# A change to a kernel

A Trainium2 kernel in raw Bass. Each change is traced through the code before it is run; then its result is given, and at the end why.

## The inputs

The reference program's inputs, by name, type and shape:

~~~text
x: float32 [4, 256, 256]
ctx_512: float32 [4, 256, 64]
L0_attn_W_DKV_w: float32 [64, 256]
L0_attn_W_DKV_b: float32 [64]
L0_attn_W_UK_w: float32 [2048, 64]
L0_attn_W_UK_b: float32 [2048]
L0_attn_W_UV_w: float32 [2048, 64]
L0_attn_W_UV_b: float32 [2048]
L0_attn_W_KR_w: float32 [64, 128]
L0_attn_W_KR_b: float32 [64]
L0_attn_W_DQ_w: float32 [192, 256]
L0_attn_W_DQ_b: float32 [192]
L0_attn_W_UQ_w: float32 [2048, 192]
L0_attn_W_UQ_b: float32 [2048]
L0_attn_W_QR_w: float32 [64, 128]
L0_attn_W_QR_b: float32 [64]
L0_attn_W_O_w: float32 [256, 2048]
L0_attn_W_O_b: float32 [256]
L0_xattn_W_k: float32 [64, 64]
L0_xattn_b_k: float32 [64]
L0_xattn_ln_gamma: float32 [256]
L0_xattn_ln_beta: float32 [256]
L0_ffn_w_router: float32 [256]
L0_ffn_wq: float32 [256, 2048]
L0_ffn_bq: float32 [2048]
L0_ffn_wk: float32 [256, 1024]
L0_ffn_bk: float32 [1024]
L0_ffn_wv: float32 [256, 1024]
L0_ffn_bv: float32 [1024]
L0_ffn_wo: float32 [2048, 256]
L0_ffn_w_gate: float32 [256, 1024]
L0_ffn_w_up: float32 [256, 1024]
L0_ffn_w_down: float32 [1024, 256]
L0_ffn_ln1_w: float32 [256]
L0_ffn_ln2_w: float32 [256]
L1_attn_w_qkv: float32 [768, 256]
L1_attn_b_qkv: float32 [768]
L1_attn_w_out: float32 [256, 256]
L1_attn_b_out: float32 [256]
L1_xattn_Wq: float32 [256, 256]
L1_xattn_Wkv_expand: float32 [512, 64]
L1_xattn_Wout: float32 [256, 256]
L1_ffn_gate_weight: float32 [28, 256]
L1_ffn_w_gate: float32 [28, 256, 176]
L1_ffn_w_up: float32 [28, 256, 176]
L1_ffn_w_down: float32 [28, 176, 256]
~~~

## The kernel

This version passes the check below. Parts that the changes do not touch are left out, as marked.

~~~python
from contextlib import ExitStack
import numpy as np
import concourse.bass as bass
from concourse import mybir
F32 = mybir.dt.float32
BF16 = mybir.dt.bfloat16
F32R = mybir.dt.float32r
ALU = mybir.AluOpType
ACT = mybir.ActivationFunctionType
X = mybir.AxisListType.X
NEG = -1.0e30
NCH = 39
class Queue:
# ... lines 14 to 20 left out
    def wait(self, toks):
# ... lines 22 to 25 left out
        for s, v in need.values():
            self.seen[s.name] = v
            self.ops.append(lambda e, s=s, v=v: e.wait_ge(s, v))
    def add(self, fn, toks=(), inc=True):
        self.wait(toks)
# ... lines 31 to 33 left out
        if inc:
            self.n += 1
            self.ops.append(lambda e, fn=fn: fn(e).then_inc(self.sem, 1))
# ... lines 37 to 45 left out
class DmaSem:
# ... lines 47 to 49 left out
    def load(self, q, out, in_, toks=()):
        q.wait(toks)
        self.n += 16
        q.ops.append(lambda e: e.dma_start(out, in_).then_inc(self.sem, 16))
        return (self.sem, self.n)
    def all(self):
        return (self.sem, self.n)
def tt(q, out, a, b, op, w=()):
    return q.add(lambda e: e.tensor_tensor(out, a, b, op), w)
def tsc(q, out, a, s1, s2, op0, op1=None, w=()):
    if op1 is None:
        return q.add(lambda e: e.tensor_scalar(out, a, s1, None, op0), w)
    return q.add(lambda e: e.tensor_scalar(out, a, s1, s2, op0, op1), w)
def stt(q, out, a, s, b, op0, op1, w=()):
    return q.add(lambda e: e.scalar_tensor_tensor(out=out, in0=a, scalar=s, in1=b, op0=op0, op1=op1), w)
def red(q, out, a, op, w=()):
    return q.add(lambda e: e.tensor_reduce(out, a, X, op), w)
def cp(q, out, a, w=()):
    return q.add(lambda e: e.tensor_copy(out, a), w)
def rec(q, out, a, w=()):
    return q.add(lambda e: e.reciprocal(out, a), w)
def act(q, out, a, func, w=(), bias=0.0, scale=1.0, accum=None):
    if accum is not None:
        return q.add(lambda e: e.activation(out, a, func, bias=bias, scale=scale, accum_out=accum), w)
    return q.add(lambda e: e.activation(out, a, func, bias=bias, scale=scale), w)
def acopy(q, out, a, w=()):
    return q.add(lambda e: e.activation(out, a, ACT.Copy), w)
def mm(q, out, l, r, start, stop, w=(), inc=False):
    q.k += l.dtype == F32
    return q.add(lambda e: e.matmul(out, l, r, start=start, stop=stop, skip_group_check=True), w, inc)
def tr(q, out, a, ident, w=(), inc=False):
    return q.add(lambda e: e.transpose(out, a, ident), w, inc)
def program(nc, D, out, debug=None):
    ctx = ExitStack()
    with ctx:
        def sb(name, shape, dt=F32):
            return ctx.enter_context(nc.sbuf_tensor(name, shape, dt))
        def sem(name):
            return ctx.enter_context(nc.semaphore(name))
        PE, V, A, G, SP = [Queue(sem("q_" + n), n == "pool") for n in ("pe", "dve", "act", "pool", "sp")]
        B = [ctx.enter_context(nc.psum_tensor(f"B{i}", [128, 512], F32)) for i in range(8)]
        free = [[] for _ in range(8)]
        x = sb("x", [128, 8, 256])
        xh = sb("xh", [128, 8, 256])
        xT = sb("xT", [128, 2, 1024])
        ctxT = sb("ctxT", [65, 1024])
        ident = sb("ident", [128, 128])
        utri = sb("utri", [128, 128])
        iota1 = sb("iota1", [128, 128])
        identb = sb("identb", [128, 128], BF16)
# ... lines 100 to 106 left out
        R1 = sb("R1", [128, 9248])
        R2 = sb("R2", [128, 13120])
        def view(R, off, *shape, parts=128):
            n = int(np.prod(shape))
            v = R[0:parts, off:off + n]
            if len(shape) == 2:
                v = v.rearrange("p (a b) -> p a b", b=shape[1])
            elif len(shape) == 3:
                v = v.rearrange("p (a b c) -> p a b c", b=shape[1], c=shape[2])
            return v
# ... lines 117 to 125 left out
        def load(group, out_, name, q=None, w=(), src=lambda d: d):
            if group not in dsems:
                dsems[group] = DmaSem(sem("d_" + group))
            return dsems[group].load(q or SP, out_, src(D[name]), w)
        def got(group):
            return dsems[group].all()
        def mark(name):
            MARKS.append((name, {"pe": PE.k, "dve": V.k}))
        def dump(n):
            mark(f"stage {n}")
            if debug:
# ... lines 137 to 139 left out
                t = dsems["dbg"].load(SP, D["dbg"][n], x[:, :, :], toks)
                V.wait([t])
        def barrier():
            toks = [q.now() for q in (PE, V, A, G)]
            for q in (PE, V, A, G, SP):
                q.wait(toks)
# ... lines 146 to 156 left out
        gb = sb("gb", [128, 2, 256])
# ... lines 158 to 174 left out
        load("k", wrb[:, :], "wrb", A)
        load("k", utri[:, :], "utri", A)
        load("k", iota1[:, :], "iota1", A)
# ... lines 178 to 183 stand in the diff
        rope = sb("rope", [128, 2, 128])
        load("f", fgu[:, :, :], "fgu")
        load("f", fwd[:, :, :], "fwd")
        load("f", rope[:, :, :], "rope")
        load("f", bqkv[:, :], "bqkv")
        fg = fgu[:, :, :].rearrange("p a b -> p (a b)")
        w1q = fg[:, 0:1536].rearrange("p (a b) -> p a b", a=2)
        b1q = fg[:, 1536:2304]
        w1o = fg[:, 2304:2816].rearrange("p (a b) -> p a b", a=2)
        b1o = fg[:, 2816:3072]
        xq = sb("xq", [128, 2, 4, 128])
        xk = sb("xk", [64, 4, 128])
        xv = fg[0:64, 3584:3840]
        xo = fg[:, 3072:3584].rearrange("p (a b) -> p a b", a=2)
        gt = sb("gt", [128, 2, 28])
        selm = bqkv[0:84, 0:NCH * 64].bitcast(BF16)
# ... lines 200 to 206 left out
        def ln(t, w, eps=1e-5):
            a = V.add(lambda e: e.bn_stats(st[:, t, :], x[:, t, :]), w)
            a = V.add(lambda e: e.bn_aggr(mv[:, t, :], st[:, t, :]), [a])
            a = tsc(V, rs[:, t:t + 1], mv[:, t, 1:2], eps, None, ALU.add, w=[a])
            a = tt(G, rs[:, t:t + 1], rs[:, t:t + 1], mh[:, 0:1], ALU.pow, [a, t_mh])
            return tsc(V, xh[:, t, :], x[:, t, :], mv[:, t, 0:1], rs[:, t:t + 1], ALU.subtract, ALU.mult, [a])
        def lnx(tiles, w):
            for t in tiles:
                a = V.add(lambda e, t=t: e.bn_stats(st[:, t, :], x[:, t, :]), w)
                a = V.add(lambda e, t=t: e.bn_aggr(mv[:, t, :], st[:, t, :]), [a])
                a = tsc(V, rs[:, t:t + 1], mv[:, t, 1:2], 1e-5, None, ALU.add, w=[a])
                rs_t[t] = tt(G, rs[:, t:t + 1], rs[:, t:t + 1], mh[:, 0:1], ALU.pow, [a, t_mh])
            yield
            for t in tiles:
                xh_t[t] = tsc(V, xh[:, t, :], x[:, t, :], mv[:, t, 0:1], rs[:, t:t + 1], ALU.subtract, ALU.mult, [rs_t[t]])
            yield
        rs_t, xh_t = {}, {}
        def xpose(t, w, bank, eng=None):
# ... lines 225 to 235 left out
        c2 = Carve(R2, 13120)
# ... lines 237 to 252 left out
        O = [c3(2, 128) for _ in range(2)]
# ... lines 254 to 264 left out
        SA = float(128) ** -0.5
# ... lines 266 to 401 left out
        for _ in latents(0, [0, 1, 2, 3, 4, 5]):
# ... lines 403 to 418 left out
        for _ in offsets(0, 3):
# ... lines 420 to 503 left out
        def OP(j):
# ... lines 505 to 512 left out
            if p == 7:
                xv_ = x[:, 2 * b:2 * b + 2, :]
# ... lines 515 to 520 left out
        def tick(n=1):
            for _ in range(n):
                while more and next(more[0], "end") == "end":
                    more.pop(0)
        QP(0)
# ... lines 526 to 541 stand in the diff
                OP(j - 4)
                if (j - 4) % 8 == 7:
                    more.append(x0((j - 4) // 8))
# ... lines 545 to 550 left out
        c2 = Carve(R2, 13120)
# ... lines 552 to 588 left out
        a2 = mm(PE, B[2][:, 4:8], ones[:, :], mT[:, 0, :], False, True, (), True)
# ... lines 590 to 603 left out
        free[3], free[4] = [t_x], [t_cs]
# ... lines 605 to 607 left out
        for hf in range(2):
# ... lines 609 to 642 left out
        for i, (eng, h0, nh) in enumerate(((V, 16, 4), (G, 20, 4), (V, 0, 4), (G, 4, 4), (V, 8, 4), (V, 12, 4))):
# ... lines 644 to 656 left out
        qk_t = {}
        for i, h0 in enumerate([16, 20, 0, 4, 8, 12]):
# ... lines 659 to 665 left out
        SF = float(128) ** -0.5
# ... lines 667 to 710 left out
        for hf in range(2):
# ... lines 712 to 727 left out
        for nm, dst in (("w1q", w1q), ("b1q", b1q), ("w1o", w1o), ("b1o", b1o), ("xv", xv), ("xo", xo)):
# ... lines 729 to 731 left out
        a2 = tt(V, xs1, xs1, xs, ALU.subtract, [t_h, t_x1])
        a = tt(V, xs1, B[6][:, 0:256], xs1, ALU.add, [a, a2])
        a = tsc(V, xs1, xs1, sm[:, 2:3], None, ALU.mult, w=[a, t_gate])
        for b in range(4):
            bk = (0, 2)[b % 2]
            for c in range(2):
                a2 = mm(PE, B[bk][:, c * 256:c * 256 + 256], SelT[:, 2 * b + c, :], xs1, True, True,
                        [a, t_selT] + free[bk], c == 1)
            xv_ = x[:, 2 * b:2 * b + 2, :]
# ... lines 741 to 746 left out
        def over_r1(name, *shape):
            nonlocal r1_at
            t = nc.alloc_sbuf_tensor_at(name, [128, *shape], F32R, offset=r1_at)
# ... lines 750 to 757 stand in the diff
        ul_ = [over_r1(f"ul{i}", 512) for i in range(2)]
        dh_ = [over_r1(f"dh{i}", 256) for i in range(4)]
        dl_ = [over_r1(f"dl{i}", 256) for i in range(4)]
        c2 = Carve(R2, 13120)
# ... lines 762 to 767 stand in the diff
        Sx = [sT(256) for _ in range(2)]
        oa = [sT(256) for _ in range(2)]
        ms = [c2(16) for _ in range(2)]
        oaT = [c2(2, 128) for _ in range(2)]
# ... lines 772 to 858 stand in the diff
                z_t[b] = zsem[b].load(SP, zin[b % 2], src, [w_t[t - 1], w_t[t]] + ([zt_t[b - 2]] if b >= 2 else []))
        def l1a_out(b):
            for q in range(2):
# ... lines 862 to 871 left out
                m = tt(V, x[:, t, :], B[1][:, 256:512], x[:, t, :], ALU.add, [m])
                free[1] = [m]
# ... lines 874 to 892 stand in the diff
        kT_ = [c2(4, 256) for _ in range(2)]
        va = [c2(2, 16, 17) for _ in range(2)]
        Px = [c2(3, 128) for _ in range(4)]
        PTx = [c2(3, 128) for _ in range(4)]
        OxT = c2(4, 256)
        Ox = view(fwd_, 0, 2, 256)
        OTx = view(fwd_, 512, 2, 256)
        mxx = [c2(4) for _ in range(4)]
        rcx = c2(2, 16)
        t_v1 = [G.add(lambda e, s=s: e.memset(va[s][:, :, :, 16:17], 1.0)) for s in range(2)][-1]
        t_ox = G.add(lambda e: e.memset(OxT, 0.0))
        negx3 = sb("negx3", [128, 3, 128], BF16)
        G.add(lambda e: e.memset(negx3[:, 1, :], 0.0))
        G.add(lambda e: e.tensor_copy(negx3[:, 0, :], negm[:, 0, :]), [got("kb")])
        t_ng = G.add(lambda e: e.tensor_copy(negx3[:, 2, :], negm[:, 0, :]))
        negx = negx3[:, :, :]
        pre = {}
        last_S, last_PV, ox_t, on_t, ot_t = {}, {}, {}, {}, {}
# ... lines 911 to 957 stand in the diff
            mm(PE, B[bk][:, 0:384], identb[:, :], negx, True, False, pre[b] + free[bk] + [t_ng])
            mm(PE, B[bk][:, 0:128], Q[:, 0:128], Kk[:, 0:128], False, True)
# ... lines 960 to 968 left out
            a = act(A, Px[m][:, 1:3, :].rearrange("p a b -> p (a b)"), B[bk][:, 128:384], ACT.Exp, (),
                    bias=mxx[m][:, 3:4], scale=SX)
            free[bk] = [a]
            xP[i] = a
# ... lines 973 to 1057 stand in the diff
        m8b = [c2(8) for _ in range(2)]
# ... lines 1059 to 1118 stand in the diff
        rd = [DmaSem(sem(f"ring{i}")) for i in range(NR)]
        steps = [(hf, c) for hf in range(2) for c in range(NCH)]
        ring_t, ring_free = {}, [[] for _ in range(NR)]
        usp, dsp, g_t, h_t, hrd, hp_t, up_pe = {}, {}, {}, {}, {}, {}, {}
        LAG = 2
        def fetch(n):
            if n < len(steps):
                ring_t[n] = rd[n % NR].load(SP, ring[n % NR], D["wmo"][steps[n][1], :, :], ring_free[n % NR])
# ... lines 1127 to 1133 stand in the diff
                a = acopy(A, dh_[d][:, :], r[:, 512:768], [hrd[n - 4]] if n >= 4 else [])
                b = tt(G, dl_[d][:, :], r[:, 512:768], dh_[d][:, :], ALU.subtract, [a])
                dsp[n] = [a, b]
                ring_free[n % NR] = [b]
                fetch(n + NR)
        def three(out_, lh, ll, rh, rl, start, stop, w, inc=False):
            mm(PE, out_, lh, rh, start, False, w)
            mm(PE, out_, lh, rl, False, False)
            return mm(PE, out_, ll, rh, False, stop, (), inc)
        def moe_up(n):
            hf, c = steps[n]
# ... lines 1145 to 1164 stand in the diff
            free[bk[2]] = [t1]
            m = n % 3
            w = [t1] + ([hrd[n - 3]] if n >= 3 else [])
            a1 = acopy(A, hh_[m][:, :], th, w)
            a2 = tt(G, hl_[m][:, :], th, hh_[m][:, :], ALU.subtract, [a1])
# ... lines 1170 to 1172 left out
        def moe_down(n):
            hf, c = steps[n]
# ... lines 1175 to 1178 left out
            for q in range(4):
                qs = slice(q * 128, q * 128 + 128)
                a = three(B[2 + q // 2][:, (q % 2) * 256:(q % 2) * 256 + 256], hh_[m][:, qs], hl_[m][:, qs],
# ... lines 1182 to 1188 stand in the diff
                    b = tt(V, xv_, B[2 + q][:, :].rearrange("p (q n) -> p q n", q=2), xv_, ALU.add, [a])
                    free[2 + q] = [b]
                    outs.append(dsems["out"].load(SP, D["outv"][:, t0:t0 + 2, :], xv_, [b]))
        def moe(hf):
            n0 = hf * NCH
# ... lines 1194 to 1200 stand in the diff
        dsems["out"] = DmaSem(sem("d_out"))
        for n in range(NR):
            fetch(n)
        def drive(main, side, ratio):
            due = 0.0
            for _ in main:
                due += ratio
                while side is not None and due >= 1.0:
                    due -= 1.0
                    if next(side, "end") == "end":
# ... lines 1211 to 1228 stand in the diff
        if debug:
            SP.wait([dsems["dbg"].all()])
        SP.wait([dsems["out"].all()])
        SP.wait([q.now() for q in (PE, V, A, G)])
# ... lines 1233 to 1269 left out
    hd = lambda w: w.reshape(16, 128, -1).transpose(1, 0, 2)
# ... lines 1271 to 1322 left out
def extra(nc, D, o):
    D["scr"] = nc.dram_tensor("scr", (4, 16, 256, 16), F32).ap()
    D["outv"] = o.rearrange("b (c p) n -> p (b c) n", p=128)
DEBUG = None
def kernel(**inputs):
# ... lines 1328 to 1331 left out
    for name, a in lay(inputs).items():
        arrays[f"in_{name}"] = a
        D[name] = nc.dram_tensor(f"in_{name}", a.shape, mybir.dt.from_np(a.dtype), kind="ExternalInput").ap()
    o = nc.dram_tensor("out_0", (4, 256, 256), F32, kind="ExternalOutput").ap()
    extra(nc, D, o)
    if DEBUG:
        D["dbg"] = nc.dram_tensor("dbg", (5, 128, 8, 256), F32, kind="ExternalOutput").ap()
# ... lines 1339 to 1343 left out
~~~

## The check

Each version is built for the chip and then run in the instruction-level simulator with its race detector on. The run must end, and the outputs must be finite and agree with the reference within bounds. A version can fail by a data race, a semaphore race, a deadlock, NaN or inf, wrong values, a read of memory that it has not written, or a refusal by the build. The simulator fills memory that was never written with NaN and refuses most reads of bytes that still belong to an earlier tile.

## Change 1, to the kernel above

~~~diff
--- before.py
+++ after.py
@@ -178,6 +178,7 @@
         load("kb", identb[:, :], "identb", A)
         load("kb", negm[:, :, :], "negm", A)
         bqkv = sb("bqkv", [128, 4096])
+        fwo_base = (nc.sbuf_base + 31) // 32 * 32
         fwo = sb("fwo", [128, 16, 256])
         fgu = sb("fgu", [128, 2, 2048])
         fwd = sb("fwd", [128, 8, 256])
@@ -526,16 +527,13 @@
         for j in range(NP + 4):
             if j < NP:
                 S(j)
-            tick()
             if 1 <= j <= NP:
                 T(j - 1)
-            tick()
             if j + 1 < NP:
                 QP(j + 1)
             tick()
             if 2 <= j <= NP + 1:
                 PV(j - 2)
-            tick()
             if 3 <= j <= NP + 2:
                 OTr(j - 3)
             if 4 <= j:
@@ -750,8 +748,10 @@
             r1_at += 4 * int(np.prod(shape))
             assert r1_at <= r1_base + 4 * 9248
             return t
-        xTh = over_r1("xTh", 2, 512)
-        xTl = over_r1("xTl", 2, 512)
+        xTh = [over_r1("xTh", 2, 512)]
+        xTl = [over_r1("xTl", 2, 512)]
+        xTh.append(nc.alloc_sbuf_tensor_at("xTh1", [128, 2, 512], F32R, offset=fwo_base))
+        xTl.append(nc.alloc_sbuf_tensor_at("xTl1", [128, 2, 512], F32R, offset=fwo_base + 4096))
         hh_ = [over_r1(f"hh{i}", 512) for i in range(3)]
         hl_ = [over_r1(f"hl{i}", 512) for i in range(3)]
         uh_ = [over_r1(f"uh{i}", 512) for i in range(2)]
@@ -762,6 +762,7 @@
         fwo_ = fwo[:, :, :].rearrange("p a b -> p (a b)")
         fwd_ = fwd[:, :, :].rearrange("p a b -> p (a b)")
         pr = fwo_
+        pr2 = view(R1, 2048, 4096)
         bq = Carve(bqkv, 4096, 2496)
         q1 = [bq(768) for _ in range(2)]
         sT = Carve(SelT[:, :, :].rearrange("p a b -> p (a b)"), 1024)
@@ -772,87 +773,53 @@
         zin = [c2(2, 256) for _ in range(2)]
         wsem = [DmaSem(sem(f"d_scrw{t}")) for t in range(8)]
         zsem = [DmaSem(sem(f"d_scrr{b}")) for b in range(4)]
-        w_t, z_t, zt_t, op_t, oT_t, l1_t, prr = {}, {}, {}, {}, {}, {}, {}
+        w_t, z_t, zt_t, op_t, oT_t, l1_t, prr, prr2, qk_t, m2_t = {}, {}, {}, {}, {}, {}, {}, {}, {}, {}
         V.wait([got("m")])
-        def l1a_proj(t):
-            a = ln(t, [])
-            a = xpose(t, [a], 0)
-            s = t % 2
+        def l1a_mm(t):
             xs_ = [xT[:, k, t * 128:t * 128 + 128] for k in range(2)]
             for k in range(2):
-                b = mm(PE, B[0][:, :], xs_[k], w1q[:, k, 0:512], k == 0, k == 1, [a, got("m")] + free[0], k == 1)
-            w = [l1_t[t - 2]] if t - 2 in l1_t else []
-            free[0] = [tt(V, q1[s][:, 0:512], B[0][:, :], b1q[:, 0:512], ALU.add, [b] + w)]
+                a = mm(PE, B[1][:, :], xs_[k], w1q[:, k, 0:512], k == 0, k == 1, [xt_t[t], got("m")] + free[1], k == 1)
             for k in range(2):
-                b = mm(PE, B[1][:, 0:256], xs_[k], w1q[:, k, 512:768], k == 0, k == 1, free[1], k == 1)
-            b = tt(V, q1[s][:, 512:768], B[1][:, 0:256], b1q[:, 512:768], ALU.add, [b])
-            free[1] = [b]
-            return b
-        def l1a_attn(t, pool, ready):
+                b = mm(PE, B[7][:, 0:256], xs_[k], w1q[:, k, 512:768], k == 0, k == 1, free[7], k == 1)
+            qk_t[t] = (a, b)
+        def l1a_add(t):
+            a, b = qk_t[t]
             s = t % 2
-            q3 = q1[s][:, 0:256].rearrange("p (h o d) -> p h o d", o=1, d=16)
-            k3 = q1[s][:, 256:512].rearrange("p (o g d) -> p o g d", o=1, d=16).to_broadcast([128, 4, 16, 16])
-            sh = [128, 4, 16, 16]
-            reds = []
-            engs = [G, V, G, V] if pool else [V] * 4
-            mt = []
-            for i in range(4):
-                pv4 = pr[:, i * 1024:(i + 1) * 1024].rearrange("p (h g d) -> p h g d", g=16, d=16)
-                mt.append(tt(engs[i], pv4, q3[:, 4 * i:4 * i + 4].to_broadcast(sh), k3, ALU.mult, [ready] + prr.get(i, [])))
-                if not pool:
-                    yield
-            for i in ((1, 3, 0, 2) if pool else range(4)):
-                pv4 = pr[:, i * 1024:(i + 1) * 1024].rearrange("p (h g d) -> p h g d", g=16, d=16)
-                Sv = Sx[s][:, i * 64:i * 64 + 64].rearrange("p (h g) -> p h g", g=16)
-                a = red(V, Sv, pv4, ALU.add, [mt[i]])
-                prr[i] = [a]
-                yield
+            w = m2_t.get(t - 2, [])
+            c = tt(V, q1[s][:, 0:512], B[1][:, :], b1q[:, 0:512], ALU.add, [a] + w)
+            free[1] = [c]
+            c = tt(V, q1[s][:, 512:768], B[7][:, 0:256], b1q[:, 512:768], ALU.add, [b])
+            free[7] = [c]
+            qk_t[t] = c
+        SH = [128, 4, 16, 16]
+        def m1(eng, t, i):
+            q3 = q1[t % 2][:, 0:256].rearrange("p (h o d) -> p h o d", o=1, d=16)
+            k3 = q1[t % 2][:, 256:512].rearrange("p (o g d) -> p o g d", o=1, d=16).to_broadcast(SH)
+            pv4 = pr[:, i * 1024:(i + 1) * 1024].rearrange("p (h g d) -> p h g d", g=16, d=16)
+            m1_t[i] = tt(eng, pv4, q3[:, 4 * i:4 * i + 4].to_broadcast(SH), k3, ALU.mult, [qk_t[t]] + prr.get(i, []))
+        m1_t = {}
+        def r1(t, i):
+            pv4 = pr[:, i * 1024:(i + 1) * 1024].rearrange("p (h g d) -> p h g d", g=16, d=16)
+            Sv = Sx[t % 2][:, i * 64:i * 64 + 64].rearrange("p (h g) -> p h g", g=16)
+            a = red(V, Sv, pv4, ALU.add, [m1_t[i]] + m2_t.get(t - 2, []))
+            prr[i] = [a]
+            return a
+        def smax1(t, a):
+            s = t % 2
             Sv = Sx[s].rearrange("p (h g) -> p h g", g=16)
             a = red(V, ms[s], Sv, ALU.max, [a])
-            msb = ms[s].rearrange("p (h o) -> p h o", o=1).to_broadcast([128, 16, 16])
-            a = tt(V, Sv, Sv, msb, ALU.subtract, [a])
-            a = act(A, Sx[s], Sx[s], ACT.Exp, [a], scale=1.0 / 16.0)
-            yield
+            a = tt(V, Sv, Sv, ms[s].rearrange("p (h o) -> p h o", o=1).to_broadcast([128, 16, 16]), ALU.subtract, [a])
+            return act(A, Sx[s], Sx[s], ACT.Exp, [a], scale=1.0 / 16.0)
+        def smax2(t, a):
+            s = t % 2
+            Sv = Sx[s].rearrange("p (h g) -> p h g", g=16)
             a = red(V, ms[s], Sv, ALU.add, [a])
             a = rec(V, ms[s], ms[s], [a])
-            a = tt(V, Sv, Sv, msb, ALU.mult, [a])
-            yield
-            tP = a
-            mt = []
-            if pool:
-                for i in range(4):
-                    Pg = Sx[s].rearrange("p (h g o) -> p g h o", g=16, o=1)[:, 4 * i:4 * i + 4].to_broadcast(sh)
-                    vg = q1[s][:, 512 + 64 * i:512 + 64 * i + 64].rearrange("p (g o d) -> p g o d", o=1, d=16).to_broadcast(sh)
-                    pv4 = pr[:, i * 1024:(i + 1) * 1024].rearrange("p (g h d) -> p g h d", h=16, d=16)
-                    mt.append(tt(engs[i], pv4, Pg, vg, ALU.mult, [tP] + prr[i]))
-                n = 0
-                for i in (1, 0, 3, 2):
-                    for g in range(4):
-                        a = mm(PE, B[0][:, 0:256], ident[:, :], pr[:, i * 1024 + g * 256:i * 1024 + g * 256 + 256],
-                               n == 0, n == 15, [mt[i]] + free[0], g == 3)
-                        n += 1
-                    prr[i] = [a]
-                a = acopy(A, oa[s], B[0][:, 0:256], [a] + ([oT_t[t - 2]] if t - 2 in oT_t else []))
-                free[0] = [a]
-                l1_t[t] = a
-                yield
-            else:
-                for i in range(4):
-                    P4 = Sx[s][:, i * 64:i * 64 + 64].rearrange("p (h o g) -> p h o g", o=1, g=16).to_broadcast(sh)
-                    vd = q1[s][:, 512:768].rearrange("p (o g d) -> p o d g", o=1, d=16).to_broadcast(sh)
-                    pv4 = pr[:, i * 1024:(i + 1) * 1024].rearrange("p (h d g) -> p h d g", g=16, d=16)
-                    mt.append(tt(V, pv4, P4, vd, ALU.mult, [tP] + prr[i]))
-                    yield
-                for i in range(4):
-                    pv4 = pr[:, i * 1024:(i + 1) * 1024].rearrange("p (h d g) -> p h d g", g=16, d=16)
-                    a = red(V, oa[s][:, i * 64:i * 64 + 64].rearrange("p (h d) -> p h d", d=16), pv4, ALU.add,
-                            [mt[i]] + ([oT_t[t - 2]] if t - 2 in oT_t else []))
-                    prr[i] = [a]
-                    yield
-                l1_t[t] = a
+            return tt(V, Sv, Sv, ms[s].rearrange("p (h o) -> p h o", o=1).to_broadcast([128, 16, 16]), ALU.mult, [a])
+        def to_scr(t, a):
             b, c = divmod(t, 2)
             dst = D["scr"][b, :, c * 128:c * 128 + 128, :].rearrange("h n d -> n h d")
-            w_t[t] = wsem[t].load(SP, dst, oa[s].rearrange("p (h d) -> p h d", d=16), [a])
+            w_t[t] = wsem[t].load(SP, dst, oa[t % 2].rearrange("p (h d) -> p h d", d=16), [a])
             oT_t[t] = w_t[t]
             if c == 1:
                 src = D["scr"][b].rearrange("(q h) (m l) d -> (h m) q (l d)", q=2, l=16)
@@ -874,19 +841,106 @@
                 x3_t[t] = tt(V, x[:, t, :], x[:, t, :], b1o, ALU.add, [m])
                 yield
         x3_t = {}
-        def l1a(tiles, pool):
-            ready = l1a_proj(tiles[0])
+        def l1a_three(tiles):
+            def m2(eng, t, i):
+                Pg = Sx[t % 2].rearrange("p (h g o) -> p g h o", g=16, o=1)[:, 4 * i:4 * i + 4].to_broadcast(SH)
+                vg = q1[t % 2][:, 512 + 64 * i:576 + 64 * i].rearrange("p (g o d) -> p g o d", o=1, d=16).to_broadcast(SH)
+                pv4 = pr2[:, i * 1024:(i + 1) * 1024].rearrange("p (g h d) -> p g h d", h=16, d=16)
+                return tt(eng, pv4, Pg, vg, ALU.mult, [p_t[t]] + prr2.get(i, []))
+            def sums(t, ii):
+                for i in ii:
+                    for g in range(4):
+                        a = mm(PE, B[0][:, 0:256], ident[:, :], pr2[:, i * 1024 + g * 256:i * 1024 + g * 256 + 256],
+                               i == 1 and g == 0, i == 2 and g == 3, [mt[t][i]] + free[0], g == 3)
+                    prr2[i] = [a]
+                if ii[-1] == 2:
+                    a = acopy(A, oa[t % 2], B[0][:, 0:256], [a] + ([oT_t[t - 2]] if t - 2 in oT_t else []))
+                    free[0] = [a]
+                    l1_t[t] = a
+                    to_scr(t, a)
+            p_t, mt = {}, {}
+            l1a_mm(tiles[0])
+            l1a_add(tiles[0])
+            yield
+            for i, e in ((0, G), (1, V), (2, G), (3, V)):
+                m1(e, tiles[0], i)
             yield
             for t in tiles:
-                nxt = ready
-                if t + 1 in tiles:
-                    nxt = l1a_proj(t + 1)
+                nx = t + 1 in tiles
+                r1(t, 1)
+                if nx:
+                    l1a_mm(t + 1)
+                yield
+                r1(t, 3)
+                if t - 1 in mt:
+                    sums(t - 1, (1, 3))
+                yield
+                if nx:
+                    l1a_add(t + 1)
+                r1(t, 0)
+                yield
+                a = r1(t, 2)
+                yield
+                a = smax1(t, a)
+                yield
+                if t - 1 in mt:
+                    sums(t - 1, (0, 2))
+                if nx:
+                    m1(G, t + 1, 0)
+                    m1(V, t + 1, 1)
                     yield
-                yield from l1a_attn(t, pool, ready)
-                ready = nxt
+                    m1(G, t + 1, 2)
+                    m1(V, t + 1, 3)
+                    yield
+                p_t[t] = smax2(t, a)
+                yield
+                mt[t] = {}
+                for i, j in ((1, 0), (3, 2)):
+                    mt[t][i] = m2(V, t, i)
+                    mt[t][j] = m2(G, t, j)
+                    yield
+                m2_t[t] = list(mt[t].values())
                 if t % 2 == 0 and t != tiles[0]:
                     yield from l1a_out(t // 2 - 1)
-            for _ in range(3):
+            t = tiles[-1]
+            sums(t, (1, 3))
+            yield
+            sums(t, (0, 2))
+            for _ in range(5):
+                yield
+            yield from l1a_out(t // 2)
+        def l1a_one(tiles):
+            l1a_mm(tiles[0])
+            l1a_add(tiles[0])
+            yield
+            for t in tiles:
+                s = t % 2
+                if t + 1 in tiles:
+                    l1a_mm(t + 1)
+                for i in range(4):
+                    m1(V, t, i)
+                    yield
+                    a = r1(t, i)
+                    yield
+                a = smax1(t, a)
+                if t + 1 in tiles:
+                    l1a_add(t + 1)
+                yield
+                tP = smax2(t, a)
+                yield
+                for i in range(4):
+                    P4 = Sx[s][:, i * 64:i * 64 + 64].rearrange("p (h o g) -> p h o g", o=1, g=16).to_broadcast(SH)
+                    vd = q1[s][:, 512:768].rearrange("p (o g d) -> p o d g", o=1, d=16).to_broadcast(SH)
+                    pv4 = pr[:, i * 1024:(i + 1) * 1024].rearrange("p (h d g) -> p h d g", g=16, d=16)
+                    a = tt(V, pv4, P4, vd, ALU.mult, [tP] + prr[i])
+                    yield
+                    a = red(V, oa[s][:, i * 64:i * 64 + 64].rearrange("p (h d) -> p h d", d=16), pv4, ALU.add,
+                            [a] + ([oT_t[t - 2]] if t - 2 in oT_t else []))
+                    prr[i] = [a]
+                    yield
+                m2_t[t] = [a]
+                to_scr(t, a)
+            for _ in range(6):
                 yield
             yield from l1a_out(tiles[-1] // 2)
         qT_ = [c2(4, 256) for _ in range(2)]
@@ -911,47 +965,68 @@
         xP, xT_t, xPT, xPV = {}, {}, {}, {}
         SX = 0.25
         x4_t = {}
-        def l1x_pre(b):
+        def xbank(b):
+            return (2, 3, 4, 5, 6) if b < 2 else (0, 0, 1, 7, 1)
+        def l1x_kv(b):
             s = b % 2
-            for t in (2 * b, 2 * b + 1):
-                a = ln(t, [x3_t[t]])
-                a = xpose(t, [a], 6, V)
+            bk = xbank(b)[4]
             bs = slice(b * 256, b * 256 + 256)
             w = [last_S[b - 2]] if b >= 2 else []
             toks = []
-            yield
+            for g in range(2):
+                for cc in range(2):
+                    m = mm(PE, B[bk][:, cc * 256:cc * 256 + 256], xk[:, 2 * g + cc, :], ctxT[0:64, bs], True, True,
+                           [got("l")] + free[bk], cc == 1)
+                m = acopy(A, kT_[s][:, 2 * g:2 * g + 2, :], B[bk][:, :].rearrange("p (c n) -> p c n", c=2), [m] + w)
+                free[bk] = [m]
+                toks.append(m)
+                yield
+            w = [last_PV[b - 2]] if b >= 2 else []
+            for c in range(2):
+                m = mm(PE, B[bk][:, c * 256:c * 256 + 256], ctxT[0:64, (2 * b + c) * 128:(2 * b + c) * 128 + 128], xv,
+                       True, True, [got("m")] + free[bk], c == 1)
+            for c in range(2):
+                m2 = acopy(A, va[s][:, c, :, 0:16], B[bk][:, c * 256:c * 256 + 256].rearrange("p (h d) -> p h d", d=16),
+                           [m, t_v1] + w)
+            free[bk] = [m2]
+            pre[b] = toks + [m2]
+            yield
+        def xpair(b, bk, dsts):
+            for i, t in enumerate((2 * b, 2 * b + 1)):
+                for c in range(2):
+                    a = tr(PE, B[bk][:, (2 * c + i) * 128:(2 * c + i) * 128 + 128], xh[:, t, c * 128:(c + 1) * 128],
+                           ident[:, :], [xh_t[t]] + free[bk], i == 1 and c == 1)
+            src = B[bk][:, :].rearrange("p (c n) -> p c n", c=2)
+            r = dsts(src, a)
+            free[bk] = r
+            return r
+        def l1x_pre(b):
+            s = b % 2
+            bk = xbank(b)[4]
+            bs = slice(b * 256, b * 256 + 256)
+            yield from lnx((2 * b, 2 * b + 1), [x3_t[2 * b], x3_t[2 * b + 1]])
+            a = xpair(b, bk, lambda src, a: [acopy(A, xT[:, :, bs], src, [a])])
+            yield
+            w = [last_S[b - 2]] if b >= 2 else []
             for g in range(2):
                 for cc in range(2):
                     c = 2 * g + cc
                     for k in range(2):
-                        m = mm(PE, B[7][:, cc * 256:cc * 256 + 256], xq[:, k, c, :], xT[:, k, bs],
-                               k == 0, k == 1, [a, got("l")] + free[7], k == 1 and cc == 1)
-                m = acopy(A, qT_[s][:, 2 * g:2 * g + 2, :], B[7][:, :].rearrange("p (c n) -> p c n", c=2), [m] + w)
-                free[7] = [m]
-                toks.append(m)
-                yield
-                for cc in range(2):
-                    m = mm(PE, B[6][:, cc * 256:cc * 256 + 256], xk[:, 2 * g + cc, :], ctxT[0:64, bs], True, True,
-                           free[6], cc == 1)
-                m = cp(V, kT_[s][:, 2 * g:2 * g + 2, :], B[6][:, :].rearrange("p (c n) -> p c n", c=2), [m] + w)
-                free[6] = [m]
-                toks.append(m)
-                yield
-            w = [last_PV[b - 2]] if b >= 2 else []
-            for c in range(2):
-                m = mm(PE, B[7][:, c * 256:c * 256 + 256], ctxT[0:64, (2 * b + c) * 128:(2 * b + c) * 128 + 128], xv,
-                       True, True, free[7], c == 1)
-            for c in range(2):
-                m2 = acopy(A, va[s][:, c, :, 0:16], B[7][:, c * 256:c * 256 + 256].rearrange("p (h d) -> p h d", d=16),
-                           [m, t_v1] + w)
-            free[7] = [m2]
-            pre[b] = toks + [m2]
-            yield
+                        m = mm(PE, B[bk][:, cc * 256:cc * 256 + 256], xq[:, k, c, :], xT[:, k, bs],
+                               k == 0, k == 1, a + [got("l")] + free[bk], k == 1 and cc == 1)
+                m = acopy(A, qT_[s][:, 2 * g:2 * g + 2, :], B[bk][:, :].rearrange("p (c n) -> p c n", c=2), [m] + w)
+                free[bk] = [m]
+                pre[b].append(m)
+                if g == 0:
+                    yield
+            preq[b] = True
+            yield
+        preq = {}
         def xs_step(b, h):
             i = b * 16 + h
             s = b % 2
             c, j = divmod(h, 4)
-            bk = 2 + i % 2
+            bk = xbank(b)[i % 2]
             r = slice(32 * j, 32 * j + 32)
             Q = qT_[s][r, c, :]
             Kk = kT_[s][r, c, :]
@@ -973,85 +1048,97 @@
         def xt_step(b, h):
             i = b * 16 + h
             m = i % 4
+            bk = xbank(b)[2]
             for c in range(3):
-                a = tr(PE, B[4][:, c * 128:c * 128 + 128], Px[m][:, c, :], ident[:, :], [xP[i]] + free[4], c == 2)
+                a = tr(PE, B[bk][:, c * 128:c * 128 + 128], Px[m][:, c, :], ident[:, :], [xP[i]] + free[bk], c == 2)
             xT_t[i] = a
             w = [a] + ([xPV[i - 4]] if i >= 4 else [])
-            a = acopy(A, PTx[m], B[4][:, 0:384].rearrange("p (c n) -> p c n", c=3), w)
-            free[4] = [a]
+            a = acopy(A, PTx[m], B[bk][:, 0:384].rearrange("p (c n) -> p c n", c=3), w)
+            free[bk] = [a]
             xPT[i] = a
         def xpv_step(b, h):
             i = b * 16 + h
             s = b % 2
             m = i % 4
             c, j = divmod(h, 4)
-            o = B[5][32 * j:32 * j + 17, 0:256]
-            mm(PE, o, va[s][:, 0, h, :], PTx[m][:, 0:2, :], True, False, [xPT[i]] + free[5])
+            bk = xbank(b)[3]
+            o = B[bk][32 * j:32 * j + 17, 0:256]
+            mm(PE, o, va[s][:, 0, h, :], PTx[m][:, 0:2, :], True, False, [xPT[i]] + free[bk])
             a = mm(PE, o[:, 128:256], va[s][:, 1, h, :], PTx[m][:, 2, :], False, True, (), True)
             xPV[i] = a
             last_PV[b] = a
             for_rows = slice(32 * j, 32 * j + 17)
             a = cp(V, OxT[for_rows, c, :], o, [a, t_ox] + ([ox_t[b - 1]] if b - 1 in ox_t else []))
-            free[5] = [a]
+            free[bk] = [a]
             ot_t[b] = a
         def x_end(b):
+            bk = xbank(b)[4]
             for qc in range(2):
                 for c in range(4):
-                    m = tr(PE, B[6][:, c * 128:c * 128 + 128], OxT[:, c, qc * 128:qc * 128 + 128], ident[:, :],
-                           [ot_t[b]] + free[6], c == 3)
+                    m = tr(PE, B[bk][:, c * 128:c * 128 + 128], OxT[:, c, qc * 128:qc * 128 + 128], ident[:, :],
+                           [ot_t[b]] + free[bk], c == 3)
                 if qc == 1:
                     ox_t[b] = m
-                src = B[6][:, :].rearrange("p (h d) -> p h d", d=32)
+                src = B[bk][:, :].rearrange("p (h d) -> p h d", d=32)
                 a = rec(V, rcx[:, qc, :], src[:, :, 16], [m])
                 a = tt(V, Ox[:, qc, :].rearrange("p (h d) -> p h d", d=16), src[:, :, 0:16],
                        rcx[:, qc, :].rearrange("p (h o) -> p h o", o=1).to_broadcast([128, 16, 16]), ALU.mult,
                        [a] + ([on_t[b - 1]] if b - 1 in on_t else []))
-                free[6] = [a]
-            yield
+                free[bk] = [a]
+                yield
             for c in range(2):
                 for qc in range(2):
-                    m = tr(PE, B[6][:, c * 256 + qc * 128:c * 256 + qc * 128 + 128], Ox[:, qc, c * 128:c * 128 + 128],
-                           ident[:, :], [a] + free[6], c == 1 and qc == 1)
+                    m = tr(PE, B[bk][:, c * 256 + qc * 128:c * 256 + qc * 128 + 128], Ox[:, qc, c * 128:c * 128 + 128],
+                           ident[:, :], [a] + free[bk], c == 1 and qc == 1)
             on_t[b] = m
-            m = acopy(A, OTx, B[6][:, :].rearrange("p (c n) -> p c n", c=2), [m] + ([x4_pe[b - 1]] if b - 1 in x4_pe else []))
-            free[6] = [m]
+            m = acopy(A, OTx, B[bk][:, :].rearrange("p (c n) -> p c n", c=2), [m] + ([x4_pe[b - 1]] if b - 1 in x4_pe else []))
+            free[bk] = [m]
+            yield
             for qc in range(2):
                 for k in range(2):
-                    a = mm(PE, B[7][:, qc * 256:qc * 256 + 256], OTx[:, k, qc * 128:qc * 128 + 128], xo[:, k, :],
-                           k == 0, k == 1, [m] + free[7], k == 1 and qc == 1)
+                    a = mm(PE, B[bk][:, qc * 256:qc * 256 + 256], OTx[:, k, qc * 128:qc * 128 + 128], xo[:, k, :],
+                           k == 0, k == 1, [m] + free[bk], k == 1 and qc == 1)
             x4_pe[b] = a
             xv_ = x[:, 2 * b:2 * b + 2, :]
-            a = tt(V, xv_, B[7][:, :].rearrange("p (q n) -> p q n", q=2), xv_, ALU.add, [a])
-            free[7] = [a]
+            a = tt(V, xv_, B[bk][:, :].rearrange("p (q n) -> p q n", q=2), xv_, ALU.add, [a])
+            free[bk] = [a]
             x4_t[b] = a
             yield
         x4_pe = {}
-        def l1x(b0, first_pre=True):
-            if first_pre:
-                yield from l1x_pre(b0)
-            late = []
+        def l1x(b0):
             heads = [(b, h) for b in (b0, b0 + 1) for h in range(16)]
-            extra_ = []
+            extra_ = [l1x_kv(b0), l1x_kv(b0 + 1)]
+            def extra():
+                if extra_ and next(extra_[0], "end") == "end":
+                    extra_.pop(0)
+            asked = []
             for i in range(len(heads) + 4):
                 if i < len(heads):
+                    b = heads[i][0]
+                    while b not in preq:
+                        if b not in asked and 2 * b + 1 in x3_t:
+                            asked.append(b)
+                            extra_.append(l1x_pre(b))
+                        extra()
+                        yield
                     xs_step(*heads[i])
-                    if i == 6:
+                    if i >= 4 and b0 + 1 not in asked and 2 * b0 + 3 in x3_t:
+                        asked.append(b0 + 1)
                         extra_.append(l1x_pre(b0 + 1))
                 if 2 <= i <= len(heads) + 1:
                     xt_step(*heads[i - 2])
                 if i >= 4:
                     xpv_step(*heads[i - 4])
-                    if heads[i - 4][1] == 15:
-                        b = heads[i - 4][0]
+                    b, hd = heads[i - 4]
+                    if hd == 15:
                         extra_.append(x_end(b))
-                        if b == b0:
-                            extra_.append(router(2 * b, 2 * b + 1))
-                if extra_ and next(extra_[0], "end") == "end":
-                    extra_.pop(0)
-                yield
+                        extra_.append(router(b))
+                yield
+                if extra_:
+                    extra()
+                    yield
             for g in extra_:
                 yield from g
-            yield from router(2 * b0 + 2, 2 * b0 + 3)
         xTm = xT
         p30 = [c2(30) for _ in range(2)]
         r30 = [c2(30) for _ in range(2)]
@@ -1059,60 +1146,61 @@
         rr = [c2(4) for _ in range(2)]
         cwr = [c2(28) for _ in range(2)]
         cwp = [sb(f"cwp{i}", [128, 3, 28], BF16) for i in range(2)]
-        cwT = fg[0:84, 3840:4096].bitcast(BF16)
+        cwT = [fg[0:84, 3840:4096].bitcast(BF16), fwo_[0:84, 2048:2304].bitcast(BF16)]
         for i in range(2):
             G.add(lambda e, i=i: e.memset(p30[i][:, 28:29], 2.0))
             t_pad = G.add(lambda e, i=i: e.memset(p30[i][:, 29:30], 3.0))
         cw_t, cwc_t, xs_t = {}, {}, {}
-        moe_last = []
-        def router(*tiles):
-            for t in tiles:
-                s = t % 2
-                bk = 6 + s
-                hs = slice((t % 4) * 128, (t % 4) * 128 + 128)
-                a = ln(t, [x4_t[t // 2]])
-                for c in range(2):
-                    a2 = tr(PE, B[bk][:, c * 128:c * 128 + 128], xh[:, t, c * 128:c * 128 + 128], ident[:, :],
-                            [a] + free[bk], c == 1)
-                src = B[bk][:, 0:256].rearrange("p (c n) -> p c n", c=2)
-                f = acopy(A, xT[:, :, t * 128:t * 128 + 128], src, [a2])
-                h_ = acopy(A, xTh[:, :, hs], src, moe_last)
-                l_ = tt(V, xTl[:, :, hs], src, xTh[:, :, hs], ALU.subtract, [h_])
-                free[bk] = [h_, l_]
-                xs_t[t] = l_
-                yield
+        def router(b):
+            tl = (2 * b, 2 * b + 1)
+            hf, c0 = divmod(b, 2)
+            bk = xbank(b)[4]
+            hs = slice(c0 * 256, c0 * 256 + 256)
+            yield from lnx(tl, [x4_t[b]])
+            def parts(src, a):
+                f = acopy(A, xT[:, :, b * 256:b * 256 + 256], src, [a])
+                h_ = acopy(A, xTh[hf][:, :, hs], src)
+                return [tt(V, xTl[hf][:, :, hs], src, xTh[hf][:, :, hs], ALU.subtract, [h_])]
+            xs_t[b] = xpair(b, bk, parts)
+            yield
+            a = xs_t[b]
+            for s, t in enumerate(tl):
                 for k in range(2):
-                    a = mm(PE, B[bk][:, 256:284], xT[:, k, t * 128:t * 128 + 128], gt[:, k, :], k == 0, k == 1,
-                           [f, l_] + free[bk], k == 1)
-                lg = B[bk][:, 256:284]
-                a = V.add(lambda e, s=s, lg=lg: e.tensor_reduce(rr[s][:, 0:1], lg, X, ALU.max, negate=True), [a])
+                    m = mm(PE, B[bk][:, s * 32:s * 32 + 28], xT[:, k, t * 128:t * 128 + 128], gt[:, k, :], k == 0, k == 1,
+                           a + free[bk], k == 1)
+            for s, t in enumerate(tl):
+                lg = B[bk][:, s * 32:s * 32 + 28]
+                a = V.add(lambda e, s=s, lg=lg: e.tensor_reduce(rr[s][:, 0:1], lg, X, ALU.max, negate=True), [m])
                 a = act(A, p30[s][:, 0:28], lg, ACT.Exp, [a, t_pad], bias=rr[s][:, 0:1], accum=rr[s][:, 1:2])
-                free[bk] = [a]
-                yield
-                a = rec(V, rr[s][:, 2:3], rr[s][:, 1:2], [a])
-                a = tsc(V, p30[s][:, 0:28], p30[s][:, 0:28], rr[s][:, 2:3], None, ALU.mult, w=[a])
-                a = V.add(lambda e, s=s: e.max(m8b[s], p30[s]), [a])
-                a = V.add(lambda e, s=s: e.match_replace(r30[s], m8b[s], p30[s], 0.0), [a])
-                a = tt(V, r30[s][:, 0:28], p30[s][:, 0:28], r30[s][:, 0:28], ALU.subtract, [a])
-                a = red(V, rr[s][:, 3:4], r30[s][:, 0:28], ALU.add, [a])
-                a = tsc(V, rr[s][:, 3:4], rr[s][:, 3:4], 1e-20, None, ALU.add, w=[a])
-                a = rec(V, rr[s][:, 3:4], rr[s][:, 3:4], [a])
-                a = tsc(V, cwr[s], r30[s][:, 0:28], rr[s][:, 3:4], None, ALU.mult, w=[a])
-                w = [cw_t[t - 2]] if t >= 2 else []
-                a = cp(V, cwp[s][:, 0, :], cwr[s], [a] + w)
-                a = tt(V, cwr[s], cwr[s], cwp[s][:, 0, :], ALU.subtract, [a])
-                a = cp(V, cwp[s][:, 1, :], cwr[s], [a])
-                a = tt(V, cwr[s], cwr[s], cwp[s][:, 1, :], ALU.subtract, [a])
-                a = cp(V, cwp[s][:, 2, :], cwr[s], [a])
-                yield
-                pb = B[bk][:, :].bitcast(BF16)
-                a = tr(PE, pb[0:84, 0:128], cwp[s][:, :, :].rearrange("p a b -> p (a b)"), identb[:, :],
-                       [a] + free[bk], True)
-                cw_t[t] = a
-                a = cp(V, cwT[:, hs], pb[0:84, 0:128], [a] + moe_last)
-                free[bk] = [a]
-                cwc_t[t] = a
-                yield
+            free[bk] = [a]
+            yield
+            tk = [[a], [a]]
+            for f in (lambda s, w: rec(V, rr[s][:, 2:3], rr[s][:, 1:2], w),
+                      lambda s, w: tsc(V, p30[s][:, 0:28], p30[s][:, 0:28], rr[s][:, 2:3], None, ALU.mult, w=w),
+                      lambda s, w: V.add(lambda e: e.max(m8b[s], p30[s]), w),
+                      lambda s, w: V.add(lambda e: e.match_replace(r30[s], m8b[s], p30[s], 0.0), w),
+                      lambda s, w: tt(V, r30[s][:, 0:28], p30[s][:, 0:28], r30[s][:, 0:28], ALU.subtract, w),
+                      lambda s, w: red(V, rr[s][:, 3:4], r30[s][:, 0:28], ALU.add, w),
+                      lambda s, w: tsc(V, rr[s][:, 3:4], rr[s][:, 3:4], 1e-20, None, ALU.add, w=w),
+                      lambda s, w: rec(V, rr[s][:, 3:4], rr[s][:, 3:4], w),
+                      lambda s, w: tsc(V, cwr[s], r30[s][:, 0:28], rr[s][:, 3:4], None, ALU.mult, w=w),
+                      lambda s, w: cp(V, cwp[s][:, 0, :], cwr[s], w + ([cw_t[b - 1]] if b else [])),
+                      lambda s, w: tt(V, cwr[s], cwr[s], cwp[s][:, 0, :], ALU.subtract, w),
+                      lambda s, w: cp(V, cwp[s][:, 1, :], cwr[s], w),
+                      lambda s, w: tt(V, cwr[s], cwr[s], cwp[s][:, 1, :], ALU.subtract, w),
+                      lambda s, w: cp(V, cwp[s][:, 2, :], cwr[s], w)):
+                for s in range(2):
+                    tk[s] = [f(s, tk[s])]
+            yield
+            pb = B[bk][:, :].bitcast(BF16)
+            for s in range(2):
+                a = tr(PE, pb[0:84, s * 128:s * 128 + 128], cwp[s][:, :, :].rearrange("p a b -> p (a b)"), identb[:, :],
+                       tk[s] + free[bk], True)
+            cw_t[b] = a
+            a = cp(V, cwT[hf][:, hs], pb[0:84, 0:256], [a])
+            free[bk] = [a]
+            cwc_t[b] = a
+            yield
         NR = 2
         ring = [c2(768) for _ in range(NR)]
         thb = [view(fwd_, 1024 + 512 * i, 512) for i in range(2)]
@@ -1127,7 +1215,7 @@
         def wsplit(n):
             if n < len(steps):
                 s, r, d = n % 2, ring[n % NR], n % 4
-                w = [ring_t[n]] + ([up_pe[n - 2]] if n >= 2 else [])
+                w = [ring_t[n]] + ([up_pe[n - 2]] if n >= 2 else [l1_t[5]])
                 a = acopy(A, uh_[s][:, :], r[:, 0:512], w)
                 b = tt(G, ul_[s][:, :], r[:, 0:512], uh_[s][:, :], ALU.subtract, [a])
                 usp[n] = [a, b]
@@ -1145,20 +1233,21 @@
             s = n % 2
             Wh = uh_[s][:, :].rearrange("p (j m) -> p j m", m=128)
             Wl = ul_[s][:, :].rearrange("p (j m) -> p j m", m=128)
-            bk = [4 + (3 * n + i) % 4 for i in range(3)]
+            bk = [4, 5, 6]
             for u in range(2):
                 for k in range(2):
-                    a = three(B[bk[u]][:, :], Wh[:, 2 * k + u, :], Wl[:, 2 * k + u, :], xTh[:, k, :], xTl[:, k, :],
-                              k == 0, k == 1, usp[n] + [xs_t[4 * hf + q] for q in range(4)] + free[bk[u]], k == 1)
+                    a = three(B[bk[u]][:, :], Wh[:, 2 * k + u, :], Wl[:, 2 * k + u, :], xTh[hf][:, k, :], xTl[hf][:, k, :],
+                              k == 0, k == 1, usp[n] + xs_t[2 * hf] + xs_t[2 * hf + 1] + free[bk[u]], k == 1)
                 if u == 0:
                     g_ = a
+                    t1 = act(A, thb[s], B[4][:, :], ACT.Silu, [g_] + ([hp_t[n - 2]] if n >= 2 else []))
+                    free[bk[0]] = [t1]
+                    yield
             up_pe[n] = a
-            a = mm(PE, B[bk[2]][:, :], selm[:, c * 128:c * 128 + 128], cwT, True, True,
-                   [cwc_t[4 * hf + q] for q in range(4)] + [got("lb")] + free[bk[2]], True)
+            a = mm(PE, B[bk[2]][:, :], selm[:, c * 128:c * 128 + 128], cwT[hf], True, True,
+                   [cwc_t[2 * hf], cwc_t[2 * hf + 1]] + [got("lb")] + free[bk[2]], True)
             gp, up, cb = [B[i][:, :] for i in bk]
             th = thb[s]
-            t1 = act(A, th, gp, ACT.Silu, [g_] + ([hp_t[n - 2]] if n >= 2 else []))
-            free[bk[0]] = [t1]
             t1 = tt(V, th, up, th, ALU.mult, [t1, a])
             free[bk[1]] = [t1]
             t1 = tt(V, th, cb, th, ALU.mult, [t1])
@@ -1182,7 +1271,6 @@
                           dh_[n % 4][:, :], dl_[n % 4][:, :], False, c == NCH - 1, h_t[n] + dsp[n], q == 3)
             hrd[n] = a
             if c == NCH - 1:
-                moe_last[:] = [a]
                 for q in range(2):
                     t0 = 4 * hf + 2 * q
                     xv_ = x[:, t0:t0 + 2, :]
@@ -1194,7 +1282,8 @@
             for c in range(NCH + LAG):
                 if c < NCH:
                     wsplit(n0 + c + 1)
-                    moe_up(n0 + c)
+                    yield from moe_up(n0 + c)
+                    yield
                 if c >= LAG:
                     moe_down(n0 + c - LAG)
                 yield
@@ -1211,18 +1300,29 @@
                         side = None
             return side
         mark("L1 start")
-        for _ in l1a(range(0, 4), True):
+        for tl in ((0, 1), (2, 3, 4, 5, 6, 7)):
+            for _ in lnx(tl, []):
+                pass
+        xt_t = {}
+        for t in range(8):
+            xt_t[t] = xpose(t, [xh_t[t]], 2 + t % 4)
+        xt_t = {t: xt_t[7] for t in range(8)}
+        side = l1a_three(range(0, 6))
+        while 1 not in x3_t:
+            next(side)
+        mark("L1A b0")
+        side = drive(l1x(0), side, 0.8)
+        for _ in side or ():
             pass
-        mark("L1A h0")
-        side = l1a(range(4, 8), False)
-        side = drive(l1x(0), side, 1.0)
         wsplit(0)
         mark("L1X h0")
-        side = drive(moe(0), side, 2.0)
+        def second():
+            yield from l1a_one(range(6, 8))
+            yield from l1x(2)
+        side = drive(moe(0), second(), 1.2)
+        mark("MoE h0")
         for _ in side or ():
             pass
-        mark("MoE h0")
-        drive(l1x(2), None, 0)
         mark("L1X h1")
         drive(moe(1), None, 0)
         mark("end")
~~~

### Trace

1. Hunks in order.
   - `fwo_base` records the address of `fwo`.
   - The QP loop loses three `tick()` calls.
   - `xTh`/`xTl` become pairs, the second pair at `fwo_base` and `fwo_base + 4096`.
   - `pr2` views R1 floats 2048 to 6143.
   - L1A is split into `l1a_mm`, `l1a_add`, `m1`, `r1`, `smax1`, `smax2`, `to_scr`, `l1a_three` and `l1a_one` (banks 0, 1, 7).
   - The cross attention takes banks from `xbank`: 2 to 6 for b<2, else 0, 1, 7. `l1x_kv`, `xpair`, `l1x_pre`, `x_end` and `l1x` are reworked.
   - `router(b)` handles two tiles, and `cwT` becomes a pair.
   - `wsplit` waits `l1_t[5]`. `moe_up` yields and uses banks 4, 5, 6. The driver is rewritten.

2. R1 aliasing. `xTh[0]` and `xTl[0]` take floats 0 to 2047, `hh_` 2048 to 3583, `hl_` 3584 to 5119 and `uh_` 5120 to 6143. So `pr2` lies exactly over `hh_`, `hl_` and `uh_`. Can `uh_` be written while `pr2` is still read? `wsplit(0)` and `wsplit(1)` wait `l1_t[5]`, the copy after the last `sums(5, ...)`. The later `hh_` writes follow matmuls that need `usp`. The aliasing closes there. Freeing the first pair brings the end to 9216 floats, within the asserted 9248.

3. `fwo` aliasing. `xTh1` and `xTl1` take 8192 bytes, floats 0 to 2047; `cwT[1]` takes 2048 to 2303. `pr` covers all 4096. The last `pr` reader is the V `red` of tile 7 in `l1a_one`. `router(2)` writes only after `xh_t`, a later V token of the same counting semaphore, so every earlier V instruction has finished.

4. L1A, tiles 0, 1 and 5. `l1a_add(1)` is emitted in iteration 0 and finds no `m2_t`, as q1 slot 1 is fresh. `l1a_add(2)` in iteration 1 waits `m2_t[0]`, four tokens from V and G. `m1(t+1, i)` waits `prr[i]`. `m2(t)` waits `prr2` from `sums(t-1)`, emitted earlier in iteration t. Bank 0's group starts at i=1, g=0 and stops at i=2, g=3; the printed code between (`l1a_mm`, `l1a_add`, `r1`) uses banks 1 and 7. For tile 5, `sums` runs after the loop, then `l1a_out(2)`. `to_scr(5)` needs `zt_t[0]`, which should come from `l1a_out(0)` in iteration 2; its inner lines are left out.

5. `xt_t = {t: xt_t[7] ...}` keeps one token. It covers the others if `xpose` evacuates on one queue; that body is left out, so nothing rests on it.

6. Cross-attention order. `extra_` starts as `[l1x_kv(b0), l1x_kv(b0+1)]`, and `l1x_pre` comes later. Is `pre[b]` defined before `pre[b].append(m)`? The list is served from its head, so `l1x_kv` has ended first. `while b not in preq` yields to the driver until `x3_t` appears, and `l1a_three` provides it.

7. Shared bank 1 for b>=2: `xt_step` and the helpers alternate there. Each helper sets `free[bk]` to its last reader before a yield, so nothing unread is left behind.

8. `x_end`. Before, both `qc` trips ran before the first `yield`; now `yield` stands inside `for qc in range(2)`. `ox_t[b] = m` is set only when `qc == 1`. `OxT = c2(4, 256)` is one buffer shared by all b. Can the next batch write it between the two trips?

9. Run `l1x(0)` by hand. At i=16, `heads[16] = (1, 0)`, so `preq` must hold 1; the next `extra()` calls exhaust the suspended `l1x_pre(1)`. At i=19, `xpv_step(0, 15)` runs, then `extra_.append(x_end(0))` and `router(0)`. After the `yield`, `extra()` runs `x_end(0)` with qc=0: transposes of `OxT[:, c, 0:128]` for four c, then V `rec` and `tt`, `free[6] = [a]`, and a stop. `ox_t` is still without key 0.

10. At i=20, `xpv_step(1, 0)` comes before any further `extra()`. Its copy is `cp(V, OxT[for_rows, c, :], o, [a, t_ox] + ([ox_t[b - 1]] if b - 1 in ox_t else []))`. Key 0 is absent, so no wait on the transposes is added. It writes rows 0 to 16, c=0, all 256 columns. Only after that does `extra()` resume `x_end(0)` with qc=1, whose first transpose reads `OxT[:, 0, 128:256]`, including those rows.

11. Does any wait order the two? The qc=1 transpose waits `[ot_t[b]] + free[bk]`: the batch-0 copy and the V `tt` of qc=0, both before the new copy in V's stream. The new copy waits for the PV matmul `a`, which stands before the transpose on PE. PE therefore may start the transpose while V is copying. The Trainium skill's architecture overview says engines run in parallel and synchronise only through semaphores, and unsynchronised access to the same memory is a hazard.

12. Could a side instruction order them by accident? One driver yield lies between the copy and qc=1, and at 0.8 at most one side step is taken there. The printed L1A steps give PE tokens from V work emitted in earlier steps, not after this copy. If some schedule did order copy before transpose, the transpose would read head 0 of batch 1 in batch 0's second half, which is wrong data. No order gives the right value except by PE winning. If leftover generators delayed `x_end`, more heads would be overwritten.

13. The same happens at b=2 to 3 inside `moe(0)`. At b=1 to 2 it does not, as `l1x(0)` drains `x_end(1)` first.

14. Router: V's `tensor_reduce` for s=1 waits only on `m`, while A's `Exp` for s=0 reads another 28 columns of the same bank. The PSUM part of the Trainium skill says ScalarE and VectorE reads of one bank and quadrant collide. That is a second, later conflict.

15. `moe_up` uses banks 4, 5, 6, `moe_down` 2 and 3, the side 0, 1 and 7. The mid-yield leaves bank 4 guarded by `free[4]`, and `thb` by `hp_t[n - 2]`. Nothing is found here.

16. Ranking: the unordered V write of `OxT` against the PE transpose in the first cross-attention pass comes first. The values would be wrong too, but the race detector should report the unordered pair before any output is compared. The forecast is a data race on `OxT`.

Verdict before the run: it fails with a data race (chance of passing: 4 in 100).

### Result

The version failed with a data race.

~~~text
RaceCondition: Single-core race (core 0)
WRITE(R2) without proper synchronization with prior op READ(R2) which is PE instruction #1547, but this WRITE is only synchronized with PE instructions through #1546.
Prior Instruction I-2163 :  PE Matmult wait:S[q_dve]>=785 out=[dt.float32@B6_set:[[512, 128], [1, 128]]] in=[dt.float32@ident_set:[[128, 128], [1, 128]], dt.float32@R2_set+9952:[[13120, 128], [1, 128]]] start_tensor_calc=True stop_tensor_calc=True is_transpose=True tile_size=(128, 128) tile_position=(0, 0) 
Current Instruction I-6565 : DVE TensorCopy wait:S[q_pe]>=476 out=[dt.float32@R2_set+9824:[[13120, 17], [1, 256]]] in=[dt.float32@B5_set:[[512, 17], [1, 256]]]  update:S[q_dve]++1
~~~

## Trying a fix

Steps 9 to 11 found it. I-2163 is the qc=1 transpose, reading `R2` at 9952, which is 9824 + 128; I-6565 is the batch-1 head-0 copy into `OxT`. Its wait `q_pe` >= 476 reaches #1546, not #1547. Both qc trips must precede the first yield.

~~~diff
--- before.py
+++ after.py
@@ -1086,5 +1086,5 @@
                        [a] + ([on_t[b - 1]] if b - 1 in on_t else []))
                 free[bk] = [a]
-                yield
+            yield
             for c in range(2):
                 for qc in range(2):
~~~

At i=19 `extra()` now emits both trips and sets `ox_t[0]`, so the copy at i=20 waits for the last transpose; b=2 to 3 runs alike. Every token waited for is emitted earlier, so no deadlock arises. No space changes. The risk is a later fault hidden so far, in `router` (step 14's two PSUM reads remain), `moe_up` or `l1a_one`; the printed waits there seem to hold. Chance of passing: 83 in 100.

The patched version failed with a data race.

~~~text
PsumBankConflict: PSUM bank conflict (core 0): Activation READ(B6) and the earlier DVE READ(B6) both use PSUM bank 6, partitions 0-31, and nothing orders them: the earlier instruction is DVE instruction #839 and engine Activation is only synchronized with DVE instructions through #838. Two engines may not access one 2048-byte PSUM bank within the same 32-partition quadrant at the same time, reads included and whether or not their bytes overlap (here partitions 0-127 on DVE and 0-127 on Activation): the bank is one single-ported RAM per partition and the hardware does not arbitrate. On trn2 the NEFF runs to completion and NRT reports TRAINIUM_NC_ERROR_TYPE_PSUM_COLLISION (NRT_EXEC_COMPLETED_WITH_ERR, code 1004), a colliding read can return corrupted data and a colliding Activation or DVE write is mostly dropped; measured for every pairing of a PE write, an Activation read or write and a DVE read or write in one block, clean across quadrants and across banks. Order the two with a semaphore wait, or put them on different banks. (neuron-cc's scheduler fences such pairs, in a pass concour
~~~

### A second try, on top of the first

The first try's cause was right: the `OxT` race is gone, and the PSUM conflict that it hid now shows, as step 14 foresaw. B6 is `bk` in `router(b)` for b<2. In the loop over `s, t`, the s=0 `tensor_reduce` gives the token that the s=0 `Exp` waits for, which fits DVE #838. The s=1 `tensor_reduce` is the next DVE instruction, fitting #839, and waits only on `m`. So V may read columns 32 to 59 while A reads columns 0 to 27 of one bank. Change 1 set it off by putting both tiles' logits in one bank. A repair must finish both reductions before either `Exp`. Two loops supply that and keep the shared bank. The message is cut after "in a pass concour".

~~~diff
--- before.py
+++ after.py
@@ -1171,6 +1171,8 @@
             for s, t in enumerate(tl):
                 lg = B[bk][:, s * 32:s * 32 + 28]
-                a = V.add(lambda e, s=s, lg=lg: e.tensor_reduce(rr[s][:, 0:1], lg, X, ALU.max, negate=True), [m])
-                a = act(A, p30[s][:, 0:28], lg, ACT.Exp, [a, t_pad], bias=rr[s][:, 0:1], accum=rr[s][:, 1:2])
+                mx = V.add(lambda e, s=s, lg=lg: e.tensor_reduce(rr[s][:, 0:1], lg, X, ALU.max, negate=True), [m])
+            for s, t in enumerate(tl):
+                lg = B[bk][:, s * 32:s * 32 + 28]
+                a = act(A, p30[s][:, 0:28], lg, ACT.Exp, [mx, t_pad], bias=rr[s][:, 0:1], accum=rr[s][:, 1:2])
             free[bk] = [a]
             yield
~~~

Both `Exp` reads now wait for `mx`, the later DVE count, which also covers the s=0 maximum, and `free[bk]` still holds the last `Exp`. No instruction or buffer is added, and the waits point only backwards. The other printed users of a shared bank pass it on through tokens: `parts` waits `h_`, and `x_end` and `l1x_kv` wait `free[bk]`. What remains is a fault in `moe(0)` or the second pass, not yet reached. Chance of passing: 82 in 100.

The patched version passed the check.

The pass bears out both cures in the simulator; the patched version was not run on a chip. Moving `yield` gives up the pause between the two halves of `x_end`. The `Exp` for s=0 now also waits for the s=1 reduction. Both tries' "must" is too strong: a second `OxT` buffer, if room were found for it, or separate banks for the logits, would also serve. The first try's "the printed waits there seem to hold" proved false for `router`. The second try's "What remains is a fault in `moe(0)` or the second pass" named only a risk: the check found no such fault.

## Why change 1 failed

The deciding rule, from the first message and the Trainium skill's architecture overview, is that engines are ordered only by semaphores. Before the change, both halves of `x_end` ran before its first `yield`, so `ox_t[0]` existed when the next batch's copy asked for it. Results on a chip could be wrong too: were the copy to come first, the second half of batch 0 would read batch 1's head 0.

The second rule, from the second message, is that ScalarE and VectorE may not access one bank and quadrant at once, even for two reads of different columns. Before, `bk = 6 + s` gave the two tiles different banks.

The trace in hindsight. Steps 8 to 11 decided it, and the first message confirms the pair that they name.

Step 2 is false in "Freeing the first pair brings the end to 9216": the first pair stays in R1, and the end is 9216 floats before and after the change. Step 16's "The values would be wrong too" is false for the reported pair: the message has the PE read first, so that transpose read batch 0's data; step 12 had named this exception. Other schedules were not run.

Step 14's second fault is real: the first try's run reported it once the `OxT` race was gone. Step 13's repeat at b=3 was not run with the fault in place; the patched version removes it. Steps 4 and 5 touched on left-out lines. Step 4 is also wrong to list `l1a_mm` among the code between the two halves of bank 0's group: `l1a_mm(t + 1)` is emitted before `sums(t - 1, (1, 3))` opens the group, which does not change the finding.

To carry over. When a `yield` is moved into a loop inside a generator, check every token that is recorded only on the loop's last trip: a wait built from `if key in dict` silently vanishes if another step reads the dictionary between trips.
